# A change to a kernel

A Trainium2 kernel in raw Bass. Each change is traced through the code before it is run; then its result is given, and at the end why.

## The inputs

From the reference program:

~~~python
kernel_name = 'mk_cond_seq_d1_seqx_r4_6f64ac'
~~~

The reference program's inputs, by name, type and shape:

~~~text
x: float32 [64, 64, 256]
itok_B_0_2: int32 [64]
L0_cond_w1_nr: float32 [256, 256]
L0_cond_b1_nr: float32 [256]
L0_cond_w2_nr: float32 [256, 256]
L0_cond_b2_nr: float32 [256]
L0_cond_w1_tsr: float32 [256, 256]
L0_cond_b1_tsr: float32 [256]
L0_cond_w2_tsr: float32 [256, 256]
L0_cond_b2_tsr: float32 [256]
L0_cond_w1_sr: float32 [256, 512]
L0_cond_b1_sr: float32 [512]
L0_cond_w2_sr: float32 [512, 256]
L0_cond_b2_sr: float32 [256]
L0_cond_w3_sr: float32 [256, 256]
L0_cond_b3_sr: float32 [256]
L0_cond_gamma: float32 [256]
L0_cond_beta: float32 [256]
~~~

## The kernel

This version passes the check below. Parts that the changes do not touch are left out, as marked.

~~~python
from contextlib import ExitStack
import concourse.bass as bass
from concourse import mybir
ALU = mybir.AluOpType
ACT = mybir.ActivationFunctionType
AX = mybir.AxisListType
F32 = mybir.dt.float32
F32R = mybir.dt.float32r
I32 = mybir.dt.int32
U32 = mybir.dt.uint32
P = 128
EPS = 1e-5
NONE, SR, TSR, NR, HALF_TSR, HALF_NR, EMPTY = range(7)
ROUTES = 4
def build_cond_mlp(nc, x, cond, w1_nr, b1_nr, w2_nr, b2_nr, w1_tsr, b1_tsr, w2_tsr, b2_tsr,
                   w1_sr, b1_sr, w2_sr, b2_sr, w3_sr, b3_sr, gamma, beta, out):
    B, T, H = x.shape
    KT = H // P
    HT = w1_sr.shape[1] // P
    PER = 512 // T
    TT = PER * T // P
    ROWS = P // PER
    SLOTS = B // PER + ROUTES - 2
    GROUPS = SLOTS + 1
    MIN_GROUPS = B // PER
    SURE = MIN_GROUPS - 1
    NROWS = B * ROWS
    PLACES = SLOTS * PER
    HPER, HTT, HROWS = PER // 2, TT // 2, 2 * ROWS
    HNROWS = B * HROWS
    FAR = 1024.0
    assert KT == 2 and HT == 4 and TT * ROWS == T and TT == 4 and B % PER == 0
    with ExitStack() as ctx:
        def sb(name, shape, dt=F32):
            return ctx.enter_context(nc.sbuf_tensor(name, shape, dt))
        def sem(name):
            return ctx.enter_context(nc.semaphore(name))
# ... lines 38 to 54 left out
        gamma_b = sb("gamma_b", [P, H])
        beta_b = sb("beta_b", [P, H])
        beta_rows = sb("beta_rows", [P, TT, H])
        ident = sb("ident", [P, P])
# ... lines 59 to 66 left out
        before = sb("before", [B, ROUTES])
# ... lines 68 to 97 left out
        next_group = sb("next_group", [B, GROUPS])
        group_id = sb("group_id", [B, GROUPS])
        group_first = sb("group_first", [B, SLOTS])
        row_place = sb("row_place", [B, P])
        row_val = sb("row_val", [B, P])
        row_at = sb("row_at", [B, P])
        load_idx = sb("load_idx", [P, SLOTS], I32)
        store_idx = sb("store_idx", [P, SLOTS], I32)
        place_id = sb("place_id", [B, PER])
        slot_places = sb("slot_places", [B, PLACES])
        seq_ones = sb("seq_ones", [B, 2])
        place = sb("place", [B, 1])
        at_place = sb("at_place", [B, PLACES + HPER])
        place_tab = sb("place_tab", [1, 2, PLACES + HPER], I32)
        zeros = sb("zeros", [1, ROUTES + 2])
        ends = sb("ends", [1, ROUTES + 2])
        ended = sb("ended", [1, GROUPS, ROUTES + 2])
        cls_f = sb("cls_f", [1, GROUPS])
        cls_tab = sb("cls_tab", [1, GROUPS], I32)
        xs = [sb(f"xs{s}", [P, TT, H]) for s in range(SLOTS)]
        xs_half = sb("xs_half", [P, HTT, H])
        x_hi = [sb(f"x_hi{p}", [P, KT, 512], F32R) for p in range(2)]
        x_lo = [sb(f"x_lo{p}", [P, KT, 512], F32R) for p in range(2)]
        h_hi = sb("h_hi", [P, HT, 512], F32R)
        h_lo = sb("h_lo", [P, HT, 512], F32R)
        f_hi = [sb(f"f_hi{p}", [P, KT, 512], F32R) for p in range(2)]
        f_lo = [sb(f"f_lo{p}", [P, KT, 512], F32R) for p in range(2)]
        stats = sb("stats", [P, TT, 6])
        neg_mean = sb("neg_mean", [P, GROUPS, TT])
        var_eps = sb("var_eps", [P, GROUPS, TT])
        rstd = sb("rstd", [P, GROUPS, TT])
        shift = sb("shift", [P, SLOTS, TT])
        def psum(name, banks):
            return ctx.enter_context(nc.psum_tensor(name, [P, banks, 512], F32))
        ps_x = psum("ps_x", KT)
        ps_a = [psum(f"ps_a{m}", 1) for m in range(2)]
        ps_b = psum("ps_b", 1)
        ps_f = psum("ps_f", 2)
        ps_z = psum("ps_z", 1)
        cond_in = sem("cond_in")
        w_in = [sem(f"w_in{i}") for i in range(7)]
        rows_in = sem("rows_in")
        bf_in = sem("bf_in")
        bias_in = sem("bias_in")
        seeded = sem("seeded")
        x_seeded = sem("x_seeded")
        bcast_in = sem("bcast_in")
        beta_rows_done = sem("beta_rows_done")
        beta_out = sem("beta_out")
        consts = sem("consts")
        pool_step = sem("pool_step")
        zeroed = sem("zeroed")
        bf_zeroed = sem("bf_zeroed")
        dve_step = sem("dve_step")
        own_done = sem("own_done")
        counts_ps = sem("counts_ps")
        place_done = sem("place_done")
        rows_ps = sem("rows_ps")
        load_idx_done = sem("load_idx_done")
        store_idx_done = sem("store_idx_done")
        at_place_done = sem("at_place_done")
        places_ps = sem("places_ps")
        place_tab_done = sem("place_tab_done")
        tab_done = sem("tab_done")
        rows_t = sem("rows_t")
        bias_done = sem("bias_done")
        bf_rounded = sem("bf_rounded")
        bf_done = sem("bf_done")
        w_hi_done = sem("w_hi_done")
        wf_hi_done = sem("wf_hi_done")
        w_lo_done = sem("w_lo_done")
        wf_lo_done = sem("wf_lo_done")
        ident_done = sem("ident_done")
        x_loaded = [sem(f"x_loaded{s}") for s in range(SLOTS)]
        half_loaded = sem("half_loaded")
        half_place_done = sem("half_place_done")
        late_slot_done = sem("late_slot_done")
        late_idx_done = sem("late_idx_done")
        half_rows_ps = sem("half_rows_ps")
        late_rows_ps = sem("late_rows_ps")
        half_idx_done = sem("half_idx_done")
        xT_ready = sem("xT_ready")
        x_hi_done = sem("x_hi_done")
        x_lo_done = sem("x_lo_done")
        mm_ready = sem("mm_ready")
        gelu_done = sem("gelu_done")
        low_done = sem("low_done")
        f_ready = sem("f_ready")
        y_done = sem("y_done")
        u_next = sem("u_next")
        u_last = sem("u_last")
        bn_done = sem("bn_done")
        agg_step = sem("agg_step")
        mv_done = sem("mv_done")
        rstd_step = sem("rstd_step")
        rstd_done = sem("rstd_done")
        z_done = sem("z_done")
        gam_pool, gam_dve = sem("gam_pool"), sem("gam_dve")
        o_pool, o_dve = sem("o_pool"), sem("o_dve")
        stored_last = sem("stored_last")
        scattered_last = sem("scattered_last")
        stored = [sem(f"stored{s}") for s in range(GROUPS)]
        ORDER_CONSTS, CONSTS = 10, 18
        WARM = 10
        EARLY = 4
        HID = 6
        SHORT, SHORT_STEP = (4, 6), (4, 2)
        def w_part(raw, src, hi, lo):
            return raw, src.rearrange("(k p) n -> p k n", p=P), hi, lo
        def w1_part(lo, hi, src):
            return w_part(w1_raw[:, :, lo:hi], src, w1_hi[:, :, lo:hi], w1_lo[:, :, lo:hi])
        def wf_part(n, route, src):
            cols = slice(route * KT * H, (route + 1) * KT * H)
            return w_part(wf_raw[:, n], src, wf_hi[:, cols].rearrange("p (k n) -> p k n", k=KT),
                          wf_lo[:, cols].rearrange("p (k n) -> p k n", k=KT))
        W_L1 = [w1_part(0, 512, w1_sr), w_part(w2_raw[:, :, :], w2_sr, w2_hi[:, :, :], w2_lo[:, :, :]),
                w1_part(512, 768, w1_tsr), w1_part(768, 1024, w1_nr)]
        W_F = [wf_part(0, SR, w3_sr), wf_part(1, TSR, w2_tsr), wf_part(2, NR, w2_nr)]
        L1_COL = {SR: 0, TSR: 512, NR: 768}
        L1_WAIT = {SR: 1, TSR: 3, NR: 4}
        def upto_x(g):
            return g + 2
        counts_pt = ps_a[0][0:B, 0, 0:ROUTES]
        ranks_pt = ps_a[0][0:B, 0, ROUTES:2 * ROUTES]
        rows_pt = ps_b[:, 0, 0:SURE]
        bias_pt = ps_a[1][:, 0, 0:16]
        places_pt = ps_z[0:1, 0, 0:2 * (PLACES + HPER)].rearrange("p (a n) -> p a n", a=2)
        half_rows_pt = ps_z[:, 0, 2 * (PLACES + HPER):2 * (PLACES + HPER) + 1]
        late_rows_pt = ps_z[:, 0, 2 * (PLACES + HPER) + 1:2 * (PLACES + HPER) + 1 + SLOTS - SURE]
        block = ctx.enter_context(nc.Block())
        def spread(row, tiles):
            return row[:, :].rearrange("p (a h) -> p a h", a=1).broadcast_to([P, tiles, H])
        def load_classes(eng, name):
            regs = [eng.alloc_register(f"{name}{s}") for s in range(GROUPS)]
            eng.load(regs, cls_tab[0:1, 0:GROUPS])
            return [eng.snap(r, min_val=0, max_val=EMPTY) for r in regs]
        def load_places(eng, regs, row, first, hi):
            eng.load(regs, place_tab[0:1, row, first:first + len(regs)])
            return [eng.snap(r, min_val=0, max_val=hi) for r in regs]
        def store_half_part(eng, seq_regs, taken_regs, first):
            eng.wait_ge(place_tab_done, 1)
            taken = load_places(eng, taken_regs, 1, PLACES + first, 1)
            seqs = load_places(eng, seq_regs, 0, PLACES + first, B - 1)
            eng.wait_ge(o_dve, 2)
            for j in range(HPER // 2):
                rows = slice((first + j) * HROWS, (first + j + 1) * HROWS)
                eng.dma_start(out[bass.ds(seqs[j], 1), :, :].rearrange("a (q t) h -> (a q) t h", t=HTT),
                              xs_half[rows, :, :], cond=(taken[j] > 0)).then_inc(stored_last, 16)
        def each_step(eng, cls, step, half, finish):
            def end(s):
                with eng.If(cls[s] < EMPTY):
                    half(s)
                with eng.Else():
                    finish(s - 1)
            for s in range(SLOTS + 1):
                if s < MIN_GROUPS:
                    step(s)
                elif s < SLOTS:
                    with eng.If(cls[s] > NR):
                        if s == MIN_GROUPS:
                            end(s)
                        else:
                            with eng.If(cls[s - 1] < HALF_TSR):
                                end(s)
                            with eng.Else():
                                pass
                    with eng.Else():
                        step(s)
                else:
                    with eng.If(cls[s - 1] < HALF_TSR):
                        end(s)
                    with eng.Else():
                        pass
        def if_next(eng, cls, s, part, half_part):
            n = s + 1
            if n < MIN_GROUPS:
                part(n)
            elif n < SLOTS:
                with eng.If(cls[n] < HALF_TSR):
                    part(n)
                with eng.Else():
# ... lines 279 to 288 left out
        def _(sp):
# ... lines 290 to 294 left out
            for r, b in ((SR, b3_sr), (TSR, b2_tsr), (NR, b2_nr)):
                sp.dma_start(bf_raw[:, r * H:(r + 1) * H], b.rearrange("(a n) -> a n", a=1).broadcast_to([2, H])
                             ).then_inc(bf_in, 16)
            for dst, b in ((gamma_b, gamma), (beta_b, beta)):
                sp.dma_start(dst[:, :], b.rearrange("(a n) -> a n", a=1).broadcast_to([P, H])
                             ).then_inc(bcast_in, 16)
# ... lines 301 to 319 left out
        def _(pool):
# ... lines 321 to 326 left out
            nc.gpsimd.affine_select(out=tri[:, :], in_=tri[:, :], compare_op=ALU.is_ge, fill=0.0,
                                    base=-1, pattern=[[1, B]], channel_multiplier=-1).then_inc(consts, 1)
            for first, n, base_at in ((0, TSR, 0), (TSR, 1, HPER), (NR, ROUTES - NR, 0)):
                nc.gpsimd.iota(steps_of[:, first:first + n, :], [[0, n], [PER, PER]], base=base_at,
                               channel_multiplier=0, allow_small_or_imprecise_dtypes=True).then_inc(consts, 1)
            nc.gpsimd.iota(full[:, :], [[PER, PER]], base=PER, channel_multiplier=0,
# ... lines 333 to 363 left out
            def gather(s):
                nc.gpsimd.indirect_dma_start(
                    out=xs[s][:, :, :].rearrange("p t h -> p (t h)"), out_offset=None, in_=x_rows,
                    in_offset=bass.IndirectOffsetOnAxis(ap=load_idx[:, s:s + 1], axis=0)
                ).then_inc(x_loaded[s], 16)
# ... lines 369 to 381 left out
            PACE = [(f_ready, 1), (y_done, 1)]
# ... lines 383 to 387 left out
            def gather_half():
                pool.wait_ge(half_idx_done, 1)
                nc.gpsimd.indirect_dma_start(
                    out=xs_half[:, :, :].rearrange("p t h -> p (t h)"), out_offset=None, in_=half_x_rows,
                    in_offset=bass.IndirectOffsetOnAxis(ap=half_load_idx[:, 0:1], axis=0)).then_inc(half_loaded, 16)
# ... lines 393 to 398 left out
            def root(g, nth=None, ts=slice(0, TT)):
                pool.wait_ge(mv_done, g + 1 if nth is None else nth)
                nc.gpsimd.tensor_tensor(rstd[:, g, ts], var_eps[:, g, ts], half[:, ts], ALU.pow
                                        ).then_inc(rstd_step, 1)
            def shifted(g, ts=slice(0, TT)):
                pool.wait_ge(rstd_step, g + 1)
                nc.gpsimd.tensor_tensor(shift[:, g, ts], rstd[:, g, ts], neg_mean[:, g, ts], ALU.mult
                                        ).then_inc(rstd_done, 1)
            def times_gamma(g, n, z_count, done):
                tiles = xs[g][:, 0:n, :]
                pool.wait_ge(z_done, TT * g + z_count)
                nc.gpsimd.tensor_tensor(tiles, tiles, spread(gamma_b, n), ALU.mult).then_inc(done, 1)
            def plus_beta(g, n):
                tiles = xs[g][:, 0:n, :]
                pool.wait_ge(gam_pool, 1)
                nc.gpsimd.tensor_tensor(tiles, tiles, spread(beta_b, n), ALU.add).then_inc(o_pool, 1)
            def scatter_rows(g, compute_op, done):
                nc.gpsimd.indirect_dma_start(
                    out=out_rows, out_offset=bass.IndirectOffsetOnAxis(ap=store_idx[:, g:g + 1], axis=0),
                    in_=xs[g][:, :, :].rearrange("p t h -> p (t h)"), in_offset=None,
                    bounds_check=last_row, oob_is_err=False, compute_op=compute_op).then_inc(done, 16)
            def add_scatter(g):
                if g == 0:
                    pool.wait_ge(store_idx_done, 1)
                    pool.wait_ge(beta_out, 16)
                pool.wait_ge(o_pool, g + 1)
                scatter_rows(g, ALU.add, stored[g])
            def last_scatter(g, dve_count):
                pool.wait_ge(o_dve, dve_count)
                scatter_rows(g, ALU.bypass, scattered_last)
            def all_stored(n):
                for s in range(n):
                    pool.wait_ge(stored[s], 16)
            def pool_group(g):
                if g > 0:
                    times_gamma(g - 1, TT, TT, o_pool)
                if g == 1:
                    gather_half()
                root(g)
                shifted(g)
                if g == 0:
                    gather(SLOTS - 1)
                if g > 0:
                    add_scatter(g - 1)
            def pool_step_of(s):
                if s > 0:
                    pool_group(s - 1)
            def pool_finish(g):
                root(g)
                times_gamma(g - 1, 2, 2, gam_pool)
                plus_beta(g - 1, 2)
                pool.wait_ge(o_pool, g)
                pool.wait_ge(o_dve, 1)
                scatter_rows(g - 1, ALU.bypass, stored[g - 1])
                last_scatter(g, 2)
                all_stored(g)
            def pool_half(g):
                times_gamma(g - 2, TT, TT, o_pool)
                add_scatter(g - 2)
                root(g - 1, g, slice(0, 2))
                shifted(g - 1, slice(0, 2))
                root(g - 1, g + 1, slice(2, TT))
                times_gamma(g - 1, 2, 2, gam_pool)
                root(g, g + 2, slice(0, HTT))
                last_scatter(g - 1, 1)
                all_stored(g - 1)
# ... lines 465 to 467 left out
        def _(act):
# ... lines 469 to 473 left out
            nc.scalar.activation(warm[:, :], ident[0:1, 0:1], ACT.Gelu)
            nc.scalar.activation(ident_r[:, :], ident[:, :], ACT.Copy).then_inc(ident_done, 1)
            def none_zero(w):
                nc.scalar.activation(
                    w[:, NONE * KT * H:(NONE + 1) * KT * H].rearrange("p (a n) -> p a n", n=P),
                    ident[:, :].rearrange("p (a n) -> p a n", a=1).broadcast_to([P, KT * H // P, P]),
                    ACT.Copy, scale=0.0).then_inc(wf_lo_done, 1)
            def w_high(i):
                act.wait_ge(w_in[i], 16)
                nc.scalar.activation(W_L1[i][2], W_L1[i][0], ACT.Copy).then_inc(w_hi_done, 1)
            def wf_high(i):
                act.wait_ge(w_in[4 + i], 16)
                nc.scalar.activation(W_F[i][2], W_F[i][0], ACT.Copy).then_inc(wf_hi_done, 1)
            def other_routes():
                for i in (2, 3):
                    w_high(i)
                for i in (1, 2):
                    wf_high(i)
            def x_high(g):
                act.wait_ge(xT_ready, upto_x(g))
                nc.scalar.activation(x_hi[g % 2][:, :, :], ps_x[:, :, :], ACT.Copy).then_inc(x_hi_done, 1)
            def x_high_half(g):
                act.wait_ge(xT_ready, upto_x(g))
                nc.scalar.activation(x_hi[g % 2][:, :, 0:HTT * P], ps_x[:, :, 0:HTT * P], ACT.Copy
                                     ).then_inc(x_hi_done, 1)
            def seed(g):
                if g == 0:
                    act.wait_ge(zeroed, 2)
                    act.wait_ge(bias_in, 16 * 3)
                else:
                    act.wait_ge(y_done, g)
                b_at = act.snap(cls[g].with_bounds(max_val=NR) * H)
                nc.scalar.activation(
                    ps_f[:, :, :].rearrange("p b (t h) -> p (b t) h", t=2),
                    bias_b[:, bass.ds(b_at, H)].rearrange("p (a h) -> p a h", a=1).broadcast_to([P, TT, H]),
                    ACT.Copy).then_inc(seeded, 1)
            def gelu(bank, hi, bias, nth, count):
                act.wait_ge(mm_ready, nth)
                nc.scalar.activation(hi, bank, ACT.Gelu, bias=bias)
                nc.scalar.activation(bank, bank, ACT.Gelu, bias=bias).then_inc(gelu_done, count)
            def gelu_second(g):
                f = f_hi[g % 2]
                with act.If(cls[g] < TSR):
                    for m, bank in ((0, ps_a[1]), (1, ps_b)):
                        gelu(bank[:, 0, :], f[:, m, :], bias_cols[:, 14 + m:15 + m], HID * g + HT + m + 1, 1)
                with act.Else():
                    pass
            def z(g, t, dst, y=None):
                nc.scalar.activation(dst, xs[g][:, t, :] if y is None else y, ACT.Identity, bias=shift[:, g, t:t + 1],
                                     scale=rstd[:, g, t:t + 1]).then_inc(z_done, 1)
            def normed(g):
                act.wait_ge(rstd_done, g + 1)
                for t in range(TT):
                    z(g, t, xs[g][:, t, :])
            def normed_second(g):
                act.wait_ge(rstd_done, g + 1)
                for t in range(TT):
                    z(g, t, xs[g][:, t, :] if t < 2 else ps_a[0][:, 0, (t - 2) * H:(t - 1) * H])
            seq_regs = [act.alloc_register(f"act_seq{j}") for j in range(HPER // 2)]
            taken_regs = [act.alloc_register(f"act_taken{j}") for j in range(HPER // 2)]
            none_zero(wf_hi)
            w_high(0)
            none_zero(wf_lo)
            w_high(1)
            wf_high(0)
            act.wait_ge(bf_in, 16 * 3)
            nc.scalar.activation(bf_round[:, :], bf_raw[:, :], ACT.Copy).then_inc(bf_rounded, 1)
            act.wait_ge(bcast_in, 16 * 2)
            nc.scalar.activation(beta_rows[:, :, :], spread(beta_b, TT), ACT.Copy).then_inc(beta_rows_done, 1)
            act.wait_ge(bias_done, 1)
            act.wait_ge(tab_done, 1)
            cls = load_classes(act, "act_cls")
            for kt in range(KT):
                act.wait_ge(xT_ready, kt + 1)
                nc.scalar.activation(x_hi[0][:, kt, :], ps_x[:, kt, :], ACT.Copy).then_inc(x_hi_done, 1)
            def act_step(s):
                f = f_hi[s % 2]
                if s > 0:
                    gelu_second(s - 1)
                    if_next(act, cls, s, x_high, x_high_half)
                    seed(s - 1)
                with act.If(cls[s] < TSR):
                    bias_at = act.snap(cls[s].with_bounds(max_val=SR) * 4)
                    banks = (ps_a[0], ps_a[1], ps_b, ps_a[0])
                    for m in range(HT):
                        gelu(banks[m][:, 0, :], h_hi[:, m, :], bias_cols[:, bass.ds(bias_at + m, 1)],
                             HID * s + m + 1, 1)
                        if s == 0 and m == 0:
                            x_high(1)
                        if s >= 2 and m == 1:
                            normed(s - 2)
                    if s == 0:
                        other_routes()
                with act.Else():
                    if s == 0:
                        other_routes()
                    bias_at = act.snap(cls[s].with_bounds(max_val=NR) * 4)
                    for m in range(2):
                        gelu(ps_a[m][:, 0, :], f[:, m, :], bias_cols[:, bass.ds(bias_at + m, 1)],
                             HID * s + SHORT[m], SHORT_STEP[m])
                        if s == 0 and m == 0:
                            x_high(1)
                    if s >= 2:
                        normed(s - 2)
            def act_finish(g):
                gelu_second(g)
                normed_second(g - 1)
                store_half_part(act, seq_regs, taken_regs, HPER // 2)
            def act_half(g):
                f = f_hi[g % 2]
                normed(g - 2)
                gelu_second(g - 1)
                bias_at = act.snap((cls[g].with_bounds(min_val=HALF_TSR, max_val=HALF_NR) - 2) * 4)
                for m in range(2):
                    gelu(ps_x[:, m, 0:HTT * P], f[:, m, 0:HTT * P], bias_cols[:, bass.ds(bias_at + m, 1)],
                         HID * g + SHORT[m], SHORT_STEP[m])
                act.wait_ge(rstd_done, g)
                for t in (0, 1):
                    z(g - 1, t, xs[g - 1][:, t, :], ps_f[:, 0, t * H:(t + 1) * H])
                store_half_part(act, seq_regs, taken_regs, HPER // 2)
            each_step(act, cls, act_step, act_half, act_finish)
        @block.vector
        def _(dve):
            step = [0]
            def chain(ins):
                step[0] += 1
                ins.then_inc(dve_step, 1)
                dve.wait_ge(dve_step, step[0])
            nc.vector.memset(bf_raw[:, NONE * H:(NONE + 1) * H], 0.0).then_inc(bf_zeroed, 1)
            nc.vector.memset(zeros[:, :], 0.0)
            nc.vector.memset(bf_parts[:, :].bitcast(F32), 0.0)
            nc.vector.memset(ones2[:, :].bitcast(F32), 1.0)
            nc.vector.memset(warm_x[:, :].bitcast(F32), 1.0)
            dve.wait_ge(cond_in, 16)
            chain(nc.vector.tensor_scalar(key[:, :], cond_col[:, :].bitcast(U32), float(NR), None, ALU.min))
            dve.wait_ge(consts, ORDER_CONSTS)
            nc.vector.tensor_scalar(own[:, :], route_id[:, :], key[:, 0:1], None, ALU.is_equal
                                    ).then_inc(own_done, 1)
            nc.vector.tensor_scalar(before[:, :], route_id[:, :], key[:, 0:1], None, ALU.is_gt)
            nc.vector.tensor_scalar(tsr_far[:, :], key[:, :], float(NR - TSR), FAR, ALU.is_equal, ALU.mult
                                    ).then_inc(dve_step, 1)
            step[0] += 1
            dve.wait_ge(own_done, 1)
            dve.wait_ge(counts_ps, 1)
            nc.vector.tensor_tensor(rank_of[:, :], ranks_pt, own[:, :], ALU.mult).then_inc(dve_step, 1)
            nc.vector.tensor_tensor(
                over[:, :, :], counts_pt.rearrange("b (r a) -> b r a", a=1).broadcast_to([B, ROUTES, PER]),
                steps_of[:, :, :], ALU.is_gt).then_inc(dve_step, 1)
            step[0] += 2
            dve.wait_ge(dve_step, step[0] - 1)
            nc.vector.tensor_reduce(rank[:, :], rank_of[:, :], AX.X, ALU.add).then_inc(dve_step, 1)
            dve.wait_ge(dve_step, step[0])
            nc.vector.tensor_tensor(
                over_before[:, :, :], over[:, :, :],
                before[:, :].rearrange("b (r a) -> b r a", a=1).broadcast_to([B, ROUTES, PER]), ALU.mult
            ).then_inc(dve_step, 1)
            nc.vector.tensor_scalar(past_tsr[:, :], over[:, TSR, :], 0.0, tsr_far[:, 0:1], ALU.is_equal, ALU.mult
                                    ).then_inc(dve_step, 1)
            step[0] += 3
            dve.wait_ge(dve_step, step[0] - 2)
            nc.vector.tensor_scalar(passed[:, 0, :], full[:, :], rank[:, 0:1], None, ALU.is_le).then_inc(dve_step, 1)
            dve.wait_ge(dve_step, step[0])
            nc.vector.scalar_tensor_tensor(out=passed[:, 1, :], in0=steps_of[:, 0, :], scalar=rank[:, 0:1],
                                           in1=past_tsr[:, :], op0=ALU.is_le, op1=ALU.mult).then_inc(dve_step, 1)
            nc.vector.tensor_reduce(base[:, :], over_before[:, :, :], AX.XY, ALU.add).then_inc(dve_step, 1)
            step[0] += 3
            dve.wait_ge(dve_step, step[0] - 1)
            chain(nc.vector.tensor_reduce(nth[:, :], passed[:, :, :], AX.XY, ALU.add))
            chain(nc.vector.scalar_tensor_tensor(out=in_place[:, :], in0=nth[:, :], scalar=-float(PER),
                                                 in1=rank[:, :], op0=ALU.mult, op1=ALU.add))
            nc.vector.tensor_scalar(in_slot[:, 0:SURE], slot_next[:, 0:SURE], base[:, 0:1], nth[:, 0:1],
                                    ALU.subtract, ALU.is_equal).then_inc(place_done, 1)
            nc.vector.scalar_tensor_tensor(out=row_at[:, :], in0=row_place[:, :], scalar=in_place[:, 0:1],
                                           in1=row_val[:, :], op0=ALU.is_equal, op1=ALU.mult
                                           ).then_inc(place_done, 1)
            nc.vector.tensor_reduce(kinds[:, 0:NR], over[:, 0:NR, :], AX.X, ALU.add).then_inc(dve_step, 1)
            nc.vector.tensor_copy(cnt[:, :], counts_pt).then_inc(dve_step, 1)
            step[0] += 2
            dve.wait_ge(rows_ps, 1)
            nc.vector.tensor_scalar(load_idx[:, 0:SURE], rows_pt, float(NROWS), float(NROWS - 1), ALU.add, ALU.min
                                    ).then_inc(load_idx_done, 1)
            nc.vector.tensor_scalar(store_idx[:, 0:SURE], rows_pt, float(NROWS), None, ALU.add
                                    ).then_inc(store_idx_done, 1)
            dve.wait_ge(dve_step, step[0])
            chain(nc.vector.tensor_scalar(kinds[:, HALF_TSR:HALF_TSR + 1], kinds[:, TSR:TSR + 1], float(PER),
                                          cnt[:, TSR:TSR + 1], ALU.mult, ALU.is_lt))
            chain(nc.vector.tensor_scalar(nr_slack[:, :], kinds[:, HALF_TSR:HALF_TSR + 1], -float(HPER), float(HPER),
                                          ALU.mult, ALU.add))
            chain(nc.vector.tensor_scalar(over_nr[:, :], steps_of[:, 0, :], nr_slack[:, 0:1], cnt[:, NR:NR + 1],
                                          ALU.add, ALU.is_lt))
            chain(nc.vector.tensor_reduce(kinds[:, NR:NR + 1], over_nr[:, :], AX.X, ALU.add))
            chain(nc.vector.tensor_scalar(kinds[:, HALF_NR:HALF_NR + 1], kinds[:, NR:NR + 1], float(PER),
                                          cnt[:, NR:NR + 1], ALU.mult, ALU.is_lt))
            nc.vector.tensor_tensor_scan(ends[:, :], kinds[0:1, :], zeros[:, :], 0.0, ALU.add, ALU.add
                                         ).then_inc(dve_step, 1)
            nc.vector.tensor_reduce(groups[:, :], kinds[:, 0:ROUTES], AX.X, ALU.add).then_inc(dve_step, 1)
            step[0] += 2
            dve.wait_ge(consts, CONSTS)
            dve.wait_ge(dve_step, step[0])
            chain(nc.vector.scalar_tensor_tensor(out=next_group[:, :], in0=slot_id[:, :], scalar=groups[:, 0:1],
                                                 in1=slot_id[:, :], op0=ALU.is_lt, op1=ALU.add))
            chain(nc.vector.scalar_tensor_tensor(out=group_id[:, :], in0=slot_next[:, :], scalar=groups[:, 0:1],
                                                 in1=next_group[:, :], op0=ALU.not_equal, op1=ALU.mult))
            chain(nc.vector.tensor_tensor(
                ended[:, :, :],
                group_id[0:1, :].rearrange("b (s r) -> b s r", r=1).broadcast_to([1, GROUPS, ROUTES + 2]),
                ends[:, :].rearrange("b (s r) -> b s r", s=1).broadcast_to([1, GROUPS, ROUTES + 2]), ALU.is_ge))
            chain(nc.vector.tensor_reduce(cls_f[:, :], ended[:, :, :], AX.X, ALU.add))
            nc.vector.tensor_copy(cls_tab[:, :], cls_f[:, :]).then_inc(tab_done, 1)
            dve.wait_ge(rows_t, 1)
# ... lines 684 to 703 left out
            def late_tables():
                nc.vector.tensor_scalar(in_slot[:, SURE:SLOTS], group_id[:, SURE:SLOTS], base[:, 0:1], nth[:, 0:1],
                                        ALU.subtract, ALU.is_equal).then_inc(late_slot_done, 1)
                nc.vector.scalar_tensor_tensor(out=half_row_at[:, :], in0=half_row_place[:, :], scalar=half_place[:, 0:1],
                                               in1=half_row_val[:, :], op0=ALU.is_equal, op1=ALU.mult
                                               ).then_inc(half_place_done, 1)
            def half_rows():
                dve.wait_ge(half_rows_ps, 1)
                dve.wait_ge(late_rows_ps, 1)
                dve.wait_ge(places_ps, 1)
                nc.vector.tensor_scalar(half_load_idx[:, :], half_rows_pt, float(HNROWS), float(HNROWS - 1),
                                        ALU.add, ALU.min).then_inc(half_idx_done, 1)
            def late_rows():
                nc.vector.tensor_scalar(load_idx[:, SURE:SLOTS], late_rows_pt, float(NROWS), float(NROWS - 1),
                                        ALU.add, ALU.min).then_inc(late_idx_done, 1)
                nc.vector.tensor_scalar(store_idx[:, SURE:SLOTS], late_rows_pt, float(NROWS), None, ALU.add
                                        ).then_inc(late_idx_done, 1)
            def w_low(i):
                dve.wait_ge(w_hi_done, i + 1)
                nc.vector.tensor_tensor(W_L1[i][3], W_L1[i][0], W_L1[i][2].bitcast(F32), ALU.subtract
                                        ).then_inc(w_lo_done, 1)
            def x_low(g):
                dve.wait_ge(x_hi_done, upto_x(g))
                nc.vector.tensor_tensor(x_lo[g % 2][:, :, :], ps_x[:, :, :], x_hi[g % 2][:, :, :].bitcast(F32),
                                        ALU.subtract).then_inc(x_lo_done, 1)
            def x_low_half(g):
                dve.wait_ge(x_hi_done, upto_x(g))
                nc.vector.tensor_tensor(x_lo[g % 2][:, :, 0:HTT * P], ps_x[:, :, 0:HTT * P],
                                        x_hi[g % 2][:, :, 0:HTT * P].bitcast(F32), ALU.subtract
                                        ).then_inc(x_lo_done, 1)
            def low(bank, hi, lo, nth, count):
                dve.wait_ge(gelu_done, nth)
                nc.vector.tensor_tensor(lo, bank, hi.bitcast(F32), ALU.subtract).then_inc(low_done, count)
            def low_second(g, m):
                bank = (ps_a[1], ps_b)[m]
                low(bank[:, 0, :], f_hi[g % 2][:, m, :], f_lo[g % 2][:, m, :], HID * g + HT + m + 1, 1)
            def moment_tiles(bank, n):
                return bank[:, 0, H:H + 2 * n].rearrange("p (t c) -> p t c", c=2)
            def whole_y(g):
                dve.wait_ge(f_ready, 2 * g + 2)
                nc.vector.tensor_tensor(xs[g][:, :, :], ps_f[:, :, :].rearrange("p b (t h) -> p (b t) h", t=2),
                                        xs[g][:, :, :], ALU.add).then_inc(y_done, 1)
                dve.wait_ge(y_done, g + 1)
                for t in range(TT):
                    nc.vector.bn_stats(stats[:, t, :], xs[g][:, t, :]).then_inc(bn_done, 1)
            def last_y(g):
                for b in range(2):
                    dve.wait_ge(f_ready, 2 * g + b + 1)
                    for t in range(2):
                        nc.vector.bn_stats(stats[:, 2 * b + t, :], ps_x[:, b, t * H:(t + 1) * H]
                                           ).then_inc(bn_done, 1)
            def moments(g, bank, n=TT):
                mv = moment_tiles(bank, n)
                dve.wait_ge(bn_done, TT * g + n)
                for t in range(n):
                    nc.vector.bn_aggr(mv[:, t, :], stats[:, t, :]).then_inc(agg_step, 1)
                dve.wait_ge(agg_step, TT * g + n)
                nc.vector.tensor_scalar(neg_mean[:, g, 0:n], mv[:, :, 0], -1.0, None, ALU.mult)
                nc.vector.tensor_scalar(var_eps[:, g, 0:n], mv[:, :, 1], EPS, None, ALU.add).then_inc(mv_done, 1)
            def gamma_beta_two(g):
                tiles = ps_a[0][:, 0, :].rearrange("p (t h) -> p t h", t=2)
                dve.wait_ge(z_done, TT * g + TT)
                nc.vector.tensor_tensor(tiles, tiles, spread(gamma_b, 2), ALU.mult).then_inc(gam_dve, 1)
                dve.wait_ge(gam_dve, 1)
                nc.vector.tensor_tensor(xs[g][:, 2:TT, :], tiles, spread(beta_b, 2), ALU.add).then_inc(o_dve, 1)
            def middle(g):
                whole_y(g)
                moments(g, ps_z)
            def bank_moments(g, bank, b):
                ts = slice(2 * b, 2 * b + 2)
                mv = moment_tiles(bank, TT)
                dve.wait_ge(bn_done, TT * g + 2 * b + 2)
                for t in (2 * b, 2 * b + 1):
                    nc.vector.bn_aggr(mv[:, t, :], stats[:, t, :]).then_inc(agg_step, 1)
                dve.wait_ge(agg_step, TT * g + 2 * b + 2)
                nc.vector.tensor_scalar(neg_mean[:, g, ts], mv[:, ts, 0], -1.0, None, ALU.mult)
                nc.vector.tensor_scalar(var_eps[:, g, ts], mv[:, ts, 1], EPS, None, ALU.add).then_inc(mv_done, 1)
            def times_gamma_first(g, tile, tiles, done):
                for t in tiles:
                    nc.vector.scalar_tensor_tensor(out=tile(t), in0=tile(t), scalar=neg_mean[:, g, t:t + 1],
                                                   in1=gamma_b[:, :], op0=ALU.add, op1=ALU.mult).then_inc(done, 1)
            def root_and_beta(g, tile, out_tile, tiles, done, roots):
                dve.wait_ge(rstd_step, roots)
                for n, t in enumerate(tiles):
                    dve.wait_ge(done, n + 1)
                    ins = nc.vector.scalar_tensor_tensor(out=out_tile[:, t, :], in0=tile(t),
                                                         scalar=rstd[:, g, t:t + 1], in1=beta_b[:, :],
                                                         op0=ALU.mult, op1=ALU.add)
                return ins
            def final(g):
                def tile(t):
                    return ps_x[:, t // 2, (t % 2) * H:(t % 2 + 1) * H]
                with dve.If(cls[g] < TSR):
                    for m in range(2):
                        low_second(g, m)
                with dve.Else():
                    pass
                last_y(g)
                moments(g, ps_b)
                dve.wait_ge(mv_done, g + 1)
                times_gamma_first(g, tile, range(TT), u_last)
                gamma_beta_two(g - 1)
                root_and_beta(g, tile, xs[g], range(TT), u_last, g + 1).then_inc(o_dve, 1)
            def dve_half(g):
                f, f_l = f_hi[g % 2], f_lo[g % 2]
                def next_tile(t):
                    return ps_f[:, t // 2, (t % 2) * H:(t % 2 + 1) * H]
                def half_tile(t):
                    return ps_a[0][:, 0, t * H:(t + 1) * H]
                def with_x(ps, x_tiles, route, n):
                    b_at = dve.snap(route * H)
                    nc.vector.tensor_tensor(
                        ps, x_tiles,
                        bias_b[:, bass.ds(b_at, H)].rearrange("p (a h) -> p a h", a=1).broadcast_to([P, n, H]),
                        ALU.add).then_inc(x_seeded, 1)
                def half_with_x():
                    dve.wait_ge(low_done, HID * (g - 1) + SHORT[0])
                    with_x(ps_a[0][:, 0, :].rearrange("p (t h) -> p t h", t=HTT), xs_half[:, :, :],
                           cls[g].with_bounds(min_val=HALF_TSR, max_val=HALF_NR) - 2, HTT)
                def next_stats(b):
                    dve.wait_ge(f_ready, 2 * (g - 1) + b + 1)
                    for t in (2 * b, 2 * b + 1):
                        nc.vector.bn_stats(stats[:, t, :], next_tile(t)).then_inc(bn_done, 1)
                with_x(ps_f[:, :, :].rearrange("p b (t h) -> p (b t) h", t=2), xs[g - 1][:, :, :],
                       cls[g - 1].with_bounds(max_val=NR), TT)
                half_with_x()
                with dve.If(cls[g - 1] < TSR):
                    for m in range(2):
                        low_second(g - 1, m)
                with dve.Else():
                    pass
                for m in range(2):
                    low(ps_x[:, m, 0:HTT * P], f[:, m, 0:HTT * P], f_l[:, m, 0:HTT * P],
                        HID * g + SHORT[m], SHORT_STEP[m])
                next_stats(0)
                bank_moments(g - 1, ps_b, 0)
                next_stats(1)
                bank_moments(g - 1, ps_b, 1)
                dve.wait_ge(mv_done, g + 1)
                times_gamma_first(g - 1, next_tile, (2, 3), u_next)
                dve.wait_ge(f_ready, 2 * g + 1)
                for t in range(HTT):
                    nc.vector.bn_stats(stats[:, t, :], half_tile(t)).then_inc(bn_done, 1)
                moments(g, ps_b, HTT)
                root_and_beta(g - 1, next_tile, xs[g - 1], (2, 3), u_next, g + 1)
                dve.wait_ge(gam_pool, 1)
                first = xs[g - 1][:, 0:2, :]
                nc.vector.tensor_tensor(first, first, spread(beta_b, 2), ALU.add).then_inc(o_dve, 1)
                dve.wait_ge(mv_done, g + 2)
                times_gamma_first(g, half_tile, range(HTT), u_last)
                root_and_beta(g, half_tile, xs_half, range(HTT), u_last, g + 2).then_inc(o_dve, 1)
            w_low(0)
            for kt in range(KT):
                dve.wait_ge(x_hi_done, kt + 1)
                nc.vector.tensor_tensor(x_lo[0][:, kt, :], ps_x[:, kt, :], x_hi[0][:, kt, :].bitcast(F32),
                                        ALU.subtract).then_inc(x_lo_done, 1)
            w_low(1)
            late_tables()
            dve.wait_ge(tab_done, 1)
            cls = load_classes(dve, "dve_cls")
            def bias_parts():
                dve.wait_ge(bf_rounded, 1)
                nc.vector.scalar_tensor_tensor(out=bf_parts[0:2, :], in0=bf_round[:, :].bitcast(F32),
                                               scalar=minus_row[:, 0:1], in1=bf_raw[:, :], op0=ALU.mult, op1=ALU.add
                                               ).then_inc(bf_done, 1)
            def norm_first(s):
                if s == 1:
                    dve.wait_ge(places_ps, 1)
                    nc.vector.tensor_copy(place_tab[:, :, :], places_pt).then_inc(place_tab_done, 1)
                if s >= 1:
                    middle(s - 1)
            def norm_second(s):
                if s == 0:
                    bias_parts()
                if s == 2:
                    dve.wait_ge(bcast_in, 16 * 2)
            def dve_step_of(s):
                f, f_l = f_hi[s % 2], f_lo[s % 2]
                if s > 0:
                    with dve.If(cls[s - 1] < TSR):
                        for m in range(2):
                            low_second(s - 1, m)
                    with dve.Else():
                        pass
                    if_next(dve, cls, s, x_low, x_low_half)
                with dve.If(cls[s] < TSR):
                    banks = (ps_a[0], ps_a[1], ps_b, ps_a[0])
                    for m in range(HT):
                        low(banks[m][:, 0, :], h_hi[:, m, :], h_lo[:, m, :], HID * s + m + 1, 1)
                        if s == 0 and m == 0:
                            x_low(1)
                            half_rows()
                            late_rows()
                        if m == 1:
                            norm_first(s)
                    if s == 0:
                        w_low(2)
                        w_low(3)
                with dve.Else():
                    if s == 0:
                        w_low(2)
                        w_low(3)
                    for m in range(2):
                        low(ps_a[m][:, 0, :], f[:, m, :], f_l[:, m, :], HID * s + SHORT[m], SHORT_STEP[m])
                        if s == 0 and m == 0:
                            x_low(1)
                            half_rows()
                            late_rows()
                    norm_first(s)
                norm_second(s)
            each_step(dve, cls, dve_step_of, dve_half, final)
        @block.tensor
        def _(pe):
            pe.wait_ge(consts, ORDER_CONSTS)
            pe.wait_ge(own_done, 1)
            nc.tensor.matmul(counts_pt, ones_b[:, :], own[:, :], start=True, stop=True)
            nc.tensor.matmul(ranks_pt, tri[:, :], own[:, :], start=True, stop=True).then_inc(counts_ps, 1)
            pe.wait_ge(place_done, 2)
            nc.tensor.matmul(rows_pt, row_at[:, :], in_slot[:, 0:SURE], start=True, stop=True).then_inc(rows_ps, 1)
            pe.wait_ge(consts, CONSTS)
            pe.wait_ge(rows_in, 16 * 4)
            nc.tensor.transpose(bias_pt, bias_rows[:, :], ident[0:16, 0:16]).then_inc(rows_t, 1)
            def transpose_x(g):
                pe.wait_ge(x_loaded[g], 16)
                for kt in range(KT):
                    for t in range(TT):
                        mm = nc.tensor.transpose(ps_x[:, kt, t * P:(t + 1) * P],
                                                 xs[g][:, t, kt * P:(kt + 1) * P], ident[:, :])
                    if g == 0 or kt == KT - 1:
                        mm.then_inc(xT_ready, 1)
            def transpose_half(g):
                pe.wait_ge(half_loaded, 16)
                for kt in range(KT):
                    for t in range(HTT):
                        mm = nc.tensor.transpose(ps_x[:, kt, t * P:(t + 1) * P],
                                                 xs_half[:, t, kt * P:(kt + 1) * P], ident[:, :])
                mm.then_inc(xT_ready, 1)
            def next_x(g):
                pe.wait_ge(x_lo_done, upto_x(g))
                transpose_x(g + 1)
            def late_products():
                pe.wait_ge(late_slot_done, 1)
                nc.tensor.matmul(late_rows_pt, row_at[:, :], in_slot[:, SURE:SLOTS], start=True, stop=True
                                 ).then_inc(late_rows_ps, 1)
                pe.wait_ge(half_place_done, 1)
                nc.tensor.matmul(half_rows_pt, half_row_at[:, :], seq_ones[:, 1:2], start=True, stop=True
                                 ).then_inc(half_rows_ps, 1)
            def layer1(cols, g, bank, count, tokens=TT * P, b=0):
                xh, xl, dst = x_hi[g % 2][:, :, 0:tokens], x_lo[g % 2][:, :, 0:tokens], bank[:, b, 0:tokens]
                for kt in range(KT):
                    if g == 0:
                        pe.wait_ge(x_hi_done, kt + 1)
                    nc.tensor.matmul(dst, w1_lo[:, kt, cols], xh[:, kt, :], start=(kt == 0), stop=False)
                    nc.tensor.matmul(dst, w1_hi[:, kt, cols], xh[:, kt, :], start=False, stop=False)
                for kt in range(KT):
                    if g == 0:
                        pe.wait_ge(x_lo_done, kt + 1)
                    mm = nc.tensor.matmul(dst, w1_hi[:, kt, cols], xl[:, kt, :], start=False, stop=(kt == KT - 1))
                mm.then_inc(mm_ready, count)
            def l1_cols(route, m):
                return slice(L1_COL[route] + m * P, L1_COL[route] + (m + 1) * P)
            def long_first(g):
                pe.wait_ge(w_lo_done, L1_WAIT[SR])
                if g > 0:
                    pe.wait_ge(low_done, HID * (g - 1) + 4)
                layer1(l1_cols(SR, 0), g, ps_a[0], 1)
                if g == 0:
                    next_x(0)
                else:
                    pe.wait_ge(low_done, HID * (g - 1) + 5)
                layer1(l1_cols(SR, 1), g, ps_a[1], 1)
            def long_rest(g):
                if g > 0:
                    pe.wait_ge(low_done, HID * (g - 1) + 6)
                else:
                    late_products()
                    pe.wait_ge(store_idx_done, 1)
                layer1(l1_cols(SR, 2), g, ps_b, 1)
                pe.wait_ge(low_done, HID * g + 1)
                layer1(l1_cols(SR, 3), g, ps_a[0], 1)
            def short_first(route, g):
                pe.wait_ge(w_lo_done, L1_WAIT[route])
                for m in range(2):
                    if g > 0:
                        pe.wait_ge(low_done, HID * (g - 1) + SHORT[m])
                    layer1(l1_cols(route, m), g, ps_a[m], SHORT_STEP[m])
                    if g == 0 and m == 0:
                        next_x(0)
                if g == 0:
                    late_products()
            def last_layer(g):
                if g == 0:
                    pe.wait_ge(wf_lo_done, 2 + len(W_F))
                    pe.wait_ge(bf_done, 1)
                pe.wait_ge(gelu_done, HID * g + HID)
                pe.wait_ge(seeded, g + 1)
                f_at = pe.snap(cls[g].with_bounds(max_val=NR) * (KT * H))
                for b in range(2):
                    last_products(g, ps_f, f_at, b, True)
            def bias_of(route):
                b_at = pe.snap(route * H)
                return bf_parts[:, bass.ds(b_at, H)].rearrange("p (a h) -> p a h", a=1).broadcast_to([P, 2, H])
            PARTS = [(t, kt) for t in range(2) for kt in range(KT)]
            def product(ps, f, weights, f_at, b, t, kt, last, onto):
                return nc.tensor.matmul(ps[:, b, t * H:(t + 1) * H], f[:, kt, (2 * b + t) * P:(2 * b + t + 1) * P],
                                        weights[:, bass.ds(f_at + kt * H, H)], start=False, stop=last,
                                        skip_group_check=onto)
            def last_high(g, ps, f_at, b, onto=False):
                for t, kt in PARTS:
                    for weights in (wf_lo, wf_hi):
                        product(ps, f_hi[g % 2], weights, f_at, b, t, kt, False, onto)
            def last_low(g, ps, f_at, b, onto=False):
                pe.wait_ge(low_done, HID * g + HID)
                for t, kt in PARTS:
                    mm = product(ps, f_lo[g % 2], wf_hi, f_at, b, t, kt, (t, kt) == PARTS[-1], onto)
                mm.then_inc(f_ready, 1)
            def last_products(g, ps, f_at, b, onto=False):
                last_high(g, ps, f_at, b, onto)
                last_low(g, ps, f_at, b, onto)
            def bias_and_x(g, ps, bias, b):
                xh, xl = x_hi[g % 2], x_lo[g % 2]
                nc.tensor.matmul(ps[:, b, :].rearrange("p (t h) -> p t h", t=2), ones2[:, :], bias,
                                 start=True, stop=False)
                for t in range(2):
                    toks = slice((2 * b + t) * P, (2 * b + t + 1) * P)
                    for kt in range(KT):
                        dst = ps[:, b, t * H + kt * P:t * H + (kt + 1) * P]
                        nc.tensor.matmul(dst, xl[:, kt, toks], ident_r[:, :], start=False, stop=False)
                        nc.tensor.matmul(dst, xh[:, kt, toks], ident_r[:, :], start=False, stop=False)
            def last_group(g):
                route = cls[g].with_bounds(max_val=NR)
                f_at = pe.snap(route * (KT * H))
                bias = bias_of(route)
                pe.wait_ge(ident_done, 1)
                for b in range(2):
                    bias_and_x(g, ps_x, bias, b)
                pe.wait_ge(gelu_done, HID * g + HID)
                for b in range(2):
                    last_products(g, ps_x, f_at, b)
            def half_first(route, g):
                pe.wait_ge(w_lo_done, L1_WAIT[route])
                for m in range(2):
                    layer1(l1_cols(route, m), g, ps_x, SHORT_STEP[m], HTT * P, m)
            def half_group(g):
# ... lines 1048 to 1057 left out
                for b in range(2):
                    last_products(g - 1, ps_f, f_at, b, True)
                f_at = pe.snap(half_route * (KT * H))
                pe.wait_ge(gelu_done, HID * g + HID)
# ... lines 1062 to 1081 left out
            def keep_busy(n):
                for i in range(n):
                    nc.tensor.matmul(ps_f[:, i % 2, :], ones2[:, :], warm_x[:, :], start=True, stop=True)
            keep_busy(WARM)
            pe.wait_ge(bias_done, 1)
# ... lines 1087 to 1110 left out
INPUTS = ["x", "itok_B_0_2"] + ["L0_cond_" + n for n in (
    "w1_nr", "b1_nr", "w2_nr", "b2_nr", "w1_tsr", "b1_tsr", "w2_tsr", "b2_tsr",
    "w1_sr", "b1_sr", "w2_sr", "b2_sr", "w3_sr", "b3_sr", "gamma", "beta")]
def kernel(**inputs):
# ... lines 1115 to 1119 left out
    for name in INPUTS:
        a = np.ascontiguousarray(inputs[name])
        arrays[f"{name}_dram"] = a
        args.append(nc.dram_tensor(f"{name}_dram", a.shape, mybir.dt.from_np(a.dtype), kind="ExternalInput").ap())
    args.append(nc.dram_tensor("out_dram", inputs["x"].shape, F32, kind="ExternalOutput").ap())
# ... lines 1125 to 1128 left out
~~~

## The check

Each version is built for the chip and then run in the instruction-level simulator with its race detector on. The run must end, and the outputs must be finite and agree with the reference within bounds. A version can fail by a data race, a semaphore race, a deadlock, NaN or inf, wrong values, a read of memory that it has not written, or a refusal by the build. The simulator fills memory that was never written with NaN and refuses most reads of bytes that still belong to an earlier tile.

## Change 1, to the kernel above

~~~diff
--- before.py
+++ after.py
@@ -185,6 +185,7 @@
         f_ready = sem("f_ready")
         y_done = sem("y_done")
         u_next = sem("u_next")
+        scaled = sem("scaled")
         u_last = sem("u_last")
         bn_done = sem("bn_done")
         agg_step = sem("agg_step")
@@ -590,6 +591,11 @@
                 act.wait_ge(rstd_done, g)
                 for t in (0, 1):
                     z(g - 1, t, xs[g - 1][:, t, :], ps_f[:, 0, t * H:(t + 1) * H])
+                act.wait_ge(rstd_step, g + 1)
+                for t in (2, 3):
+                    act.wait_ge(u_next, t - 1)
+                    nc.scalar.activation(xs[g - 1][:, t, :], ps_f[:, 1, (t - 2) * H:(t - 1) * H], ACT.Copy,
+                                         scale=rstd[:, g - 1, t:t + 1]).then_inc(scaled, 1)
                 store_half_part(act, seq_regs, taken_regs, HPER // 2)
             each_step(act, cls, act_step, act_half, act_finish)
         @block.vector
@@ -845,10 +851,10 @@
                 for t in range(HTT):
                     nc.vector.bn_stats(stats[:, t, :], half_tile(t)).then_inc(bn_done, 1)
                 moments(g, ps_b, HTT)
-                root_and_beta(g - 1, next_tile, xs[g - 1], (2, 3), u_next, g + 1)
                 dve.wait_ge(gam_pool, 1)
-                first = xs[g - 1][:, 0:2, :]
-                nc.vector.tensor_tensor(first, first, spread(beta_b, 2), ALU.add).then_inc(o_dve, 1)
+                dve.wait_ge(scaled, 2)
+                nc.vector.tensor_tensor(xs[g - 1][:, :, :], xs[g - 1][:, :, :], spread(beta_b, TT), ALU.add
+                                        ).then_inc(o_dve, 1)
                 dve.wait_ge(mv_done, g + 2)
                 times_gamma_first(g, half_tile, range(HTT), u_last)
                 root_and_beta(g, half_tile, xs_half, range(HTT), u_last, g + 2).then_inc(o_dve, 1)
~~~

### Trace

1. Hunks.
- Hunk 1 adds the semaphore `scaled`.
- Hunk 2, in `act_half`: waits on `rstd_step` and `u_next`, then two Copy activations that read `ps_f[:, 1]` and `rstd[:, g-1, 2:4]`, write `xs[g-1][:, 2:4]` and increment `scaled`.
- Hunk 3, in `dve_half`: removes `root_and_beta(g - 1, ...)`, adds `dve.wait_ge(scaled, 2)`, and widens the beta add from tiles 0:2 to all four.
- `half_group` on PE is partly left out and is not relied on.

2. Reach. `each_step` calls `half(s)` at most once, for s ≥ `MIN_GROUPS`, when `cls[s] < EMPTY`. The hunks sit in no loop over groups, so `scaled` and `u_next` start at 0. Whether the inputs take this branch depends on `cond`, which is not given.

3. `rstd_step` in `pool_half(g)`, with g = 4 as an example. Steps 0..3 ran `pool_group` 0..2, leaving 3 = g-1.
- `root(g - 1, g, slice(0, 2))` gives 4.
- `root(g - 1, g + 1, slice(2, TT))` gives 5 and writes `rstd[:, 3, 2:4]`.
- `root(g, g + 2, ...)` gives 6.
ACT waits for g+1 = 5, the value the removed DVE call used, and that root writes the scale before ACT reads it. Could the third root supply 5 instead? It needs `mv_done` 6, issued after the increment to 5 that the second root waits on, and it follows that root on the Pool queue.

4. `u_next`. `times_gamma_first(g - 1, next_tile, (2, 3), u_next)` increments once per tile: 1 after t=2, 2 after t=3. ACT waits `t - 1`, so 1 for t=2 and 2 for t=3. `next_tile(2)` is `ps_f[:, 1, 0:H]` and `next_tile(3)` is `ps_f[:, 1, H:2H]`. With KT = 2, H = 256, so both tiles lie in one 512-column bank on all 128 partitions. ACT's slices `(t - 2) * H:(t - 1) * H` match them. Per byte, each read follows its writer.

5. Does `u_next >= 1` alone keep ACT off the bank while DVE writes tile 3 in place? It orders the t=2 read only after DVE's t=2 write. The Trainium skill, "PSUM — Partial Sum Buffer", states that two engines on one bank and quadrant collide even at disjoint columns. Before, only DVE touched bank 1 here. The other wait has to be examined.

6. Does `act.wait_ge(rstd_step, g + 1)` close it? That root waits `mv_done >= g + 1`. This value comes from the `var_eps` write of `bank_moments(g - 1, ps_b, 1)`: 3 before the half, 4 after b=0, 5 after b=1. DVE then runs `dve.wait_ge(mv_done, g + 1)` and only afterwards `times_gamma_first`. The Pool root therefore runs in parallel with both DVE writes and carries no knowledge of the t=3 write.

7. Do earlier ACT waits close it? `act.wait_ge(rstd_done, g)` comes from `shifted(g - 1, slice(0, 2))`, which descends from `mv_done` = g, earlier still. The two `z` calls read `ps_f[:, 0]` with no further wait. So ACT's read of `ps_f[:, 1, 0:256]` is released at `u_next` = 1, just as DVE's next instruction reads and writes `ps_f[:, 1, 256:512]`. No semaphore orders the two. This is an unordered ACT read against a DVE write in one bank.

8. The t=3 read waits `u_next >= 2`, after both DVE writes. Later DVE work touches `ps_a[0]` and `ps_b` only. PE's writes to `ps_f` bank 1 ended at `f_ready` 2(g-1)+2, which `next_stats(1)` waited for ahead of `u_next`. That read is clean.

9. Writes to `xs[g-1][:, 2:4]`. The last earlier reader is DVE's `with_x`, ahead of `times_gamma_first` on the same queue and several waits back. Pool's `times_gamma(g - 1, 2, 2, gam_pool)` touches tiles 0:2 only. The beta add waits `gam_pool` 1 and `scaled` 2, which covers all four tiles. `last_scatter(g - 1, 1)` still waits on its `o_dve` increment.

10. Removed waits: `rstd_step >= g+1` and `u_next` 1, 2 on DVE. All three now reach DVE through `scaled`. The last `root_and_beta` keeps `rstd_step >= g+2`.

11. Deadlock? ACT needs `u_next` and `rstd_step`, both produced before `dve.wait_ge(scaled, 2)` or independently of it. `store_half_part` waits `o_dve` 2 only after both `scaled` increments. No cycle forms.

12. Values and operands. Tiles 2 and 3 become (y − mean)·gamma·rstd, plus beta from DVE, as before. The output is fp32 in SBUF and the input is PSUM. The scale is a `[128,1]` fp32 pointer, which the Trainium skill, "ScalarE: Activation LUTs", lists as a form an ACTIVATE takes. One more semaphore is small against the 256 on the core, of which some are reserved.

13. Weighing. Counts, values and liveness close. The open item is step 7: the t=2 activation shares bank 1 of `ps_f` with DVE's t=3 write, and the missing order holds on every schedule that enters the half path. The forecast is a PSUM bank conflict reported as a data race. A pass would need inputs that skip `half`, or a detector that tracks only bytes.

Verdict before the run: it fails with a data race (chance of passing: 20 in 100).

### Result

The version failed with a data race.

~~~text
PsumBankConflict: PSUM bank conflict (core 0): Activation READ(ps_f) and the earlier DVE WRITE(ps_f) both use PSUM bank 6, partitions 0-31, and nothing orders them: the earlier instruction is DVE instruction #187 and engine Activation is only synchronized with DVE instructions through #186.
Prior Instruction I-2427 : DVE TensorScalarPtr out=[dt.float32@ps_f_set+768:[[1024, 128], [1, 256]]] in=[dt.float32@ps_f_set+768:[[1024, 128], [1, 256]], dt.float32@neg_mean_set+31:[[44, 128], [1, 1]], dt.float32@gamma_b_set:[[256, 128], [1, 256]]] op0=AluOpType.add reverse0=False op1=AluOpType.mult reverse1=False apply_transpose=False is_tensor_scalar_addr=False is_scalar_tensor_tensor=True is_tensor_tensor_scan=False negate_second_output=False  update:S[u_next]++1
Current Instruction I-1235 : ACT Activation wait:S[u_next]>=1 out=[dt.float32@xs7_set+512:[[1024, 128], [1, 256]]] in=[dt.float32@ps_f_set+512:[[1024, 128], [1, 256]], 0, dt.float32@rstd_set+30:[[44, 128], [1, 1]], 0] func=ActivationFunctionType.Copy  update:S[scaled]++1
~~~

## Trying a fix

Step 7 found this fault. The read is the t = 2 Copy (`ps_f_set+512`, wait `u_next` >= 1); DVE #187 is the t = 3 `times_gamma_first` write (`+768`), and ACT knows DVE only through #186. A repair must put both reads after `u_next` 2; the t = 3 read already waits for it.

~~~diff
--- before.py
+++ after.py
@@ -593,6 +593,6 @@
                     z(g - 1, t, xs[g - 1][:, t, :], ps_f[:, 0, t * H:(t + 1) * H])
                 act.wait_ge(rstd_step, g + 1)
+                act.wait_ge(u_next, 2)
                 for t in (2, 3):
-                    act.wait_ge(u_next, t - 1)
                     nc.scalar.activation(xs[g - 1][:, t, :], ps_f[:, 1, (t - 2) * H:(t - 1) * H], ACT.Copy,
                                          scale=rstd[:, g - 1, t:t + 1]).then_inc(scaled, 1)
~~~

With `u_next` 2 awaited before either Copy, both DVE writes to bank 1 of `ps_f` precede both ACT reads. `u_next` gets exactly two increments, neither depending on `scaled`, so no cycle forms. Later printed DVE work avoids `ps_f`. The remaining risks are an order on `rstd` or `xs[g - 1]` that the first report hid, and the left-out part of `half_group`; both look small. Chance of passing: 88 in 100.

The patched version passed the check.

The pass confirms that awaiting `u_next` 2 before both Copies leaves no unordered pair on `ps_f` bank 6, and that the forecast's remaining risks, a hidden order on `rstd` or `xs[g - 1]` and `half_group`, did not show in this run; the patched version was not run on a chip. The patch cures the fault. The try's "must" is too strict: DVE's t = 3 write could instead wait for ACT's t = 2 read. The patch gives up only the early release of the tile 2 Copy; the rest of the change stays.

## Why change 1 failed

The rule is on the Trainium skill page "PSUM — Partial Sum Buffer": two engines on one bank and quadrant collide, even at disjoint columns. In the original kernel these tiles were read by `root_and_beta` on DVE itself, the engine that wrote them, while ACT's `z` calls read only `ps_f[:, 0]`.

On a chip, an overlap would raise `PSUM_COLLISION`, status 1004, with wrong reads by that page (not run). Overlap depends on when Pool's root finishes.

The trace in hindsight. Step 7 decided it. Steps 5 and 6 hold: step 5 showed that `u_next` 1 orders the t = 2 read only after the t = 2 write, and step 6 excluded `rstd_step`.

The result settles both doubts of step 13: the inputs enter `half`, and the detector tracks PSUM banks, not only bytes. The operands `xs7_set` and `rstd_set+30` (7·4+2) give g − 1 = 7, so g = 8; g = 4 in step 3 was only an example, and the counts 3, 4 and 5 in step 6 follow it. Step 8's remark on PE's writes rests partly on `half_group`, whose opening and closing lines are left out; the patched version's pass reports nothing against it.

To carry over. When a PSUM read moves to a second engine and waits tile by tile, check whether the producer's next tile lies in the same bank and quadrant. If it does, the wait must cover every access, read or write, of the other engine to that bank and quadrant that is not otherwise ordered against the read.
